# A change to a kernel

A Trainium2 kernel in raw Bass. Each change is traced through the code before it is run; then its result is given, and at the end why.

## The inputs

From the reference program:

~~~python
kernel_name = 'mk_xattn_ffn_d4_seqx_r8_7ae67a'
~~~

The reference program's inputs, by name, type and shape:

~~~text
x: float32 [8, 256, 128]
ctx_1024: float32 [8, 256, 128]
fside_BxSxS2_0: float32 [8, 256, 256]
mask_BxSxS2_bk0: bool [8, 256, 256]
mask_Bx1xSxS2_ik1: int32 [8, 1, 256, 256]
mask_Bx1xSxS2_if1: int32 [8, 1, 256, 256]
L0_xattn_position_bias: float32 [16, 256, 256]
L0_xattn_Wq: float32 [1024, 128]
L0_xattn_Wk: float32 [1024, 128]
L0_xattn_Wv: float32 [1024, 128]
L0_xattn_Wo: float32 [128, 1024]
L0_ffn_keys: float32 [16, 128]
L0_ffn_w1: float32 [16, 512, 128]
L0_ffn_b1: float32 [16, 512]
L0_ffn_w2: float32 [16, 128, 512]
L0_ffn_b2: float32 [16, 128]
L0_ffn_rw: float32 [16, 128]
L0_ffn_rb: float32 [16]
L1_xattn_Wq: float32 [128, 128]
L1_xattn_bq: float32 [128]
L1_xattn_Wk: float32 [128, 128]
L1_xattn_bk: float32 [128]
L1_xattn_Wv: float32 [128, 128]
L1_xattn_bv: float32 [128]
L1_xattn_Wo: float32 [128, 128]
L1_xattn_bo: float32 [128]
L1_ffn_gate_w: float32 [8, 128]
L1_ffn_lb_bias: float32 [8]
L1_ffn_expert_gate_w: float32 [8, 64, 128]
L1_ffn_expert_up_w: float32 [8, 64, 128]
L1_ffn_expert_down_w: float32 [8, 128, 64]
L1_ffn_shared_gate_w: float32 [128, 128]
L1_ffn_shared_up_w: float32 [128, 128]
L1_ffn_shared_down_w: float32 [128, 128]
L2_ffn_gate_w: float32 [16, 128]
L2_ffn_w1: float32 [16, 64, 128]
L2_ffn_w2: float32 [16, 128, 64]
L2_ffn_sfc1: float32 [256, 128]
L2_ffn_sfc2: float32 [256, 128]
L2_ffn_sfc3: float32 [128, 256]
L3_xattn_Wq: float32 [128, 128]
L3_xattn_bq: float32 [128]
L3_xattn_Wk: float32 [128, 128]
L3_xattn_bk: float32 [128]
L3_xattn_Wv: float32 [128, 128]
L3_xattn_bv: float32 [128]
L3_xattn_Wo: float32 [128, 128]
L3_xattn_bo: float32 [128]
L3_ffn_fast_b: float32 [16, 16]
L3_ffn_w_fc: float32 [512, 128]
L3_ffn_w_proj: float32 [128, 512]
L3_ffn_u: float32 [512, 16]
L3_ffn_v: float32 [16, 128]
L3_ffn_gate: float32 []
~~~

## The kernel

This version passes the check below. Parts that the changes do not touch are left out, as marked.

~~~python
from collections import namedtuple
from contextlib import ExitStack
from itertools import product
import numpy as np
import concourse.bass as bass
from concourse import mybir
F32 = mybir.dt.float32
F16 = mybir.dt.float16
BF16 = mybir.dt.bfloat16
I32 = mybir.dt.int32
U32 = mybir.dt.uint32
U8 = mybir.dt.uint8
ALU = mybir.AluOpType
ACT = mybir.ActivationFunctionType
AX = mybir.AxisListType
P = 128
B = 8
S = 256
SB = S // P
D = 128
TILES = B * SB
CHUNK = 512
CT = CHUNK // P
CHUNKS = B * S // CHUNK
H = 16
HG = 4
# ... lines 27 to 31 left out
E1, I1 = 8, 64
E2, I2 = 16, 64
# ... lines 34 to 42 left out
    base = (np.arange(0, DH, 2) + 0.4 * DH) / (1.4 * DH)
    scale = base[None, :] ** (pos / 512.0)[:, None]
# ... lines 45 to 48 left out
    turn = []
# ... lines 50 to 55 left out
    turn = np.stack(turn).reshape(4, SB, P, D).transpose(2, 0, 1, 3)
# ... lines 57 to 62 left out
    expert = (np.arange(EMAX)[:, None, None] == 2 * np.arange(EMAX // 2)[None, :, None] + p[None, None, :] // 64)
# ... lines 64 to 66 left out
    at = np.broadcast_to(np.arange(EMAX, dtype=float), (P, EMAX))
# ... lines 68 to 73 left out
    def __init__(self, eng, sem):
        self.eng, self.sem, self.base, self.n = eng, sem, 0, 0
    def step(self, ins):
        ins.then_inc(self.sem, 1)
        self.n += 1
        return self
    def settle(self):
        self.eng.wait_ge(self.sem, self.base + self.n)
    def turn(self, i, per, first=0):
        self.start, self.per = self.base + self.n, per
        self.base, self.n = i * per + (self.start - first * per), 0
    def turned(self, turns):
        assert self.n == self.per, (self.n, self.per)
        self.base, self.n = self.start + turns * self.per, 0
def wait(eng, sem, value):
    if isinstance(value, int) and value <= 0:
        return
    eng.wait_ge(sem, value)
# ... lines 92 to 94 left out
def build(nc, io, out, upto=99):
    ctx = ExitStack()
    with ctx:
        def sem(name):
            return ctx.enter_context(nc.semaphore(name))
        psum = ctx.enter_context(nc.psum_tensor("bank", [P, 8 * 512], F32))
        bank = [psum[:, k * 512:(k + 1) * 512] for k in range(8)]
        width = 53100
        sbuf = ctx.enter_context(nc.sbuf_tensor("sbuf", [P, width], F32))
        top = [0]
        def take(shape, dt=F32):
# ... lines 106 to 113 left out
            if len(shape) == 3:
                flat = flat.rearrange("p (a b c) -> p a b c", b=shape[1], c=shape[2])
            return flat
        x = take([TILES, D])
        xn_t = take([B * S])
        eye = take([P])
        eye16 = take([P], BF16)
        ones = take([P])
        drop = take([2 * HG, P], BF16)
# ... lines 123 to 128 stand in the diff
        var = take([TILES])
        rstd = take([TILES])
        xn_part = [take([SB, D]) for _ in range(2)]
        near = {name: take(shape) for name, shape in (("keys_t", [EMAX]), ("rw_t", [EMAX]), ("rb", [EMAX]), ("b2", [D]), ("at", [EMAX]))}
        g0, g0b, key2 = (take([EMAX]) for _ in range(3))
        phases = top[0]
        top[0] = 36800
        far = {}
# ... lines 137 to 151 left out
        far_in = sem("far_in")
# ... lines 153 to 158 left out
        FAR_LOADS = len(far)
        x_done = sem("x_done")
        x_steps = [0]
        programs = {"sync": [], "gpsimd": [], "scalar": [], "vector": [], "tensor": []}
        dve_chain = sem("dve_chain")
        chains = {}
        def dve(eng):
            if "v" not in chains:
                chains["v"] = Chain(eng, dve_chain)
            return chains["v"]
# ... lines 169 to 184 left out
        nrm_xn = sem("nrm_xn")
        nrm_turned = sem("nrm_turned")
        nrm_xt = sem("nrm_xt")
        g_const = sem("g_const")
        g_psum = sem("g_psum")
        g_val = sem("g_val")
        g_exp = sem("g_exp")
        g_ready = sem("g_ready")
        g_turned = sem("g_turned")
        g_t = sem("g_t")
        norms = [0]
        count = {"const": 0, "psum": 0, "val": 0, "exp": 0, "ready": 0, "turned": 0}
        top[0] = phases
        gates = take([TILES, EMAX])
        small_gates = take([TILES, EMAX])
        gates_t = take([B * S])
        logits = take([TILES, EMAX])
        top8 = take([TILES, 8])
        index = take([TILES, 8], U32)
        indexf = take([TILES, 8])
        wk = take([TILES, 8])
        wsum = take([TILES])
        wrec = take([TILES])
        hit = take([TILES, EMAX])
        hitw = take([TILES, EMAX])
        assert top[0] <= phases + 4096
        chosen = take([TILES, EMAX])
        sums = take([2 * E1])
        wmean = take([4])
        expert1 = take([E1 // 2, P])
        xn = take([TILES, D])
        body = top[0]
        class Norm:
            def __init__(self, turned=True, whole=False):
                self.base = B * norms[0]
                norms[0] += 1
                self.whole = whole
                self.tbase = B * turns[0]
                turns[0] += turned
            def ready(self, k):
                return self.tbase + k + 1
# ... lines 226 to 237 left out
            def power(self, g, a, b):
                at = slice(SB * a, SB * b)
                g.wait_ge(nrm_dve, self.base + b)
                g.tensor_tensor(rstd[:, at], var[:, at], half[:, at], ALU.pow).then_inc(nrm_rstd, b - a)
# ... lines 242 to 261 left out
            def turn(self, pe, a, b, to):
                pe.wait_ge(nrm_xn, self.base + b)
                for k in range(a, b):
                    for j in range(SB):
                        at = ((k - a) * SB + j) * P
                        last = pe.transpose(to[:, at:at + P], self.tile(k)[:, j, :], eye)
                last.then_inc(nrm_turned, b - a)
            def copy(self, act, a, b, src):
                act.wait_ge(nrm_turned, self.tbase + b)
                act.activation(xn_t[:, a * S:b * S], src[:, 0:(b - a) * S], ACT.Copy).then_inc(nrm_xt, b - a)
        turns = [0]
        def norm(need_t=True):
            nm = Norm(need_t, True)
            at_x = x_steps[0]
            def vector(v):
                wait(v, x_done, at_x)
                nm.stats(v, 0, B)
                for k in range(CHUNKS):
                    nm.scale(v, 2 * k, 2 * k + 2)
            def pool(g):
                nm.power(g, 0, B)
            def tensor(pe):
                for k in range(CHUNKS):
                    if k >= 2:
                        pe.wait_ge(nrm_xt, nm.ready(2 * k - 3))
                    nm.turn(pe, 2 * k, 2 * k + 2, bank[k % 2])
            def scalar(act):
                for k in range(CHUNKS):
                    nm.copy(act, 2 * k, 2 * k + 2, bank[k % 2])
            programs["vector"].append(vector)
            programs["gpsimd"].append(pool)
            if need_t:
                programs["tensor"].append(tensor)
                programs["scalar"].append(scalar)
            return nm
        def gate(layer, nm):
# ... lines 298 to 306 left out
            def wide(col):
                return col.unsqueeze(2).to_broadcast([P, TILES, E])
# ... lines 309 to 314 left out
                    c.step(v.tensor_tensor(L, got, far["lb1"].unsqueeze(1).to_broadcast([P, TILES, E]), ALU.add))
# ... lines 316 to 361 left out
                    v.tensor_scalar(expert1[0:E], far["expert"][0:E, 0:E // 2, :], wmean[0:E, 2:3], None, ALU.mult)\
# ... lines 363 to 377 left out
            def tensor(pe):
# ... lines 379 to 391 left out
                for k in range(CHUNKS):
                    for j in range(CT):
                        last = pe.transpose(bank[4 + k][0:E, j * P:(j + 1) * P], source[:, CT * k + j, 0:E], eye)
                    last.then_inc(g_turned, 1)
            programs["vector"].append(vector)
# ... lines 397 to 403 stand in the diff
            s = {k: sem(L + k) for k in (
# ... lines 405 to 427 left out
            HW = 2 * S
            JOBS, QK = 5, 4
            PER_BATCH, AHEAD = PAIRS, 3
            EXPS = 4
            S_BANK, W_BANK, O_BANK, PR, TR = (0, 1), (2, 3), (4, 5), 6, 7
# ... lines 433 to 435 left out
            VW = GROUPS * (HG * 32 + DH)
# ... lines 437 to 481 left out
            def pool(g):
                def split_(b, k):
# ... lines 484 to 490 left out
                    g.tensor_tensor((qs, ks)[kind][b % 2][:, 2 * pair:2 * pair + 2, :],
                                    x32[:, n, :].rearrange("p (a b) -> p a b", b=S),
                                    high[:, n, :].rearrange("p (a b) -> p a b", b=S), ALU.add).then_inc(s["halved"], 1)
# ... lines 494 to 499 stand in the diff
                    if b == 0:
# ... lines 501 to 560 left out
                def mix(Q, part):
# ... lines 562 to 567 left out
                    for m in range(SB):
                        for j in range(HG):
# ... lines 570 to 572 left out
                            last = pe.matmul(bank[O_BANK[b % 2]][32 * j:32 * j + 32, part * S:part * S + S], lhs,
                                             exps[:, (2 * Q + j // 2) % EXPS, at:at + S], start=g == part == m == 0,
                                             stop=g == GROUPS - 1 and m == SB - 1, skip_group_check=True)
# ... lines 576 to 581 stand in the diff
                        pe.wait_ge(x_done, x0 + b)
# ... lines 583 to 599 left out
                        maxima(0)
# ... lines 601 to 606 stand in the diff
                        scores(u + AHEAD)
                    if u >= 2:
# ... lines 609 to 618 stand in the diff
                act.wait_ge(s["ready"], 3)
                def project(b, k):
                    act.wait_ge(s["projected"], b * JOBS + k + 1)
                    src = job_bank(b, k)
# ... lines 623 to 653 left out
                for u in range(B * PER_BATCH):
                    b, n = divmod(u, PER_BATCH)
                    if masked and n % 2 and u // 2 + 1 < B * GROUPS:
                        maxima(u // 2 + 1)
# ... lines 658 to 665 stand in the diff
                c.step(v.memset(parts, 0.0)).settle()
                c.step(v.memset(part_of[:, :, :, 2], -LIFT)).settle()
                v.tensor_scalar(bqs, bq, DH ** -0.5, None, ALU.mult).then_inc(s["ready"], 1)
# ... lines 669 to 683 left out
            def vector(v):
# ... lines 685 to 687 left out
                def scores(u):
                    v.wait_ge(s["scored"], u + 1)
                    at = slice(2 * (u % 2), 2 * (u % 2) + 2)
                    v.tensor_reduce(row_max[:, (u // 2) % 2, :, at].rearrange("p m j -> p j m"),
                                    s_pair.rearrange("p (j m c) -> p j m c", j=2, c=S), AX.X, ALU.max).then_inc(s["maxed"], 1)
# ... lines 693 to 696 left out
                    v.tensor_scalar(part_of[:, :, :, 0], rm, FLOOR, None, ALU.max).then_inc(s["cut"], 1)
# ... lines 698 to 728 left out
                for u in range(B * PER_BATCH):
# ... lines 730 to 732 left out
                    if u + AHEAD < B * PER_BATCH:
                        scores(u + AHEAD)
                        if (u + AHEAD) % 2:
# ... lines 736 to 747 stand in the diff
                ahead["masks"] = lambda v, k: masks(v, 0, k)
# ... lines 749 to 753 left out
        def wide_attention(nm, after, lead):
# ... lines 755 to 781 left out
            HW = 2 * S
            VS = DH0 + 2
            JOBS, QK, NP, AHEAD, BEHIND = 12, 8, PAIRS, 3, 2
# ... lines 785 to 1190 left out
                    v.tensor_scalar(part_of[:, :, :, 0], rm, FLOOR, None, ALU.max).then_inc(s["cut"], 1)
# ... lines 1192 to 1267 left out
        def experts0(nm, after, ahead):
# ... lines 1269 to 1292 left out
            LOW_AHEAD, ADDED_AHEAD = 4, 2
# ... lines 1294 to 1297 left out
            HT = TILES // 2
# ... lines 1299 to 1320 left out
            def halves(g, k):
                c = slice(k * CHUNK, (k + 1) * CHUNK)
                if k == 0:
                    g.sem_inc(s["low"], LOW_AHEAD)
                g.wait_ge(nrm_xt, nm.ready(2 * k + 1))
                g.tensor_copy(x16[:, 0, c], xn_t[:, c]).then_inc(s["x16"], 1)
                g.wait_ge(s["x16"], 2 * k + 1)
# ... lines 1328 to 1333 stand in the diff
                v.scalar_tensor_tensor(w1_16[p][:, 1, :], w1[p], SCALE, w1_16[p][:, 0, :], ALU.mult, ALU.subtract)
                v.scalar_tensor_tensor(w2_16[p][:, 1, :], w2[p], SCALE, w2_16[p][:, 0, :], ALU.mult, ALU.subtract)\
                 .then_inc(s["w16"], 1)
            def wide(col):
                return col.unsqueeze(2).to_broadcast([P, HT, E0])
# ... lines 1339 to 1357 left out
                    v.tensor_tensor(L, got, g0b.unsqueeze(1).to_broadcast([P, HT, E0]), ALU.add).then_inc(s["val"], 1)
# ... lines 1359 to 1378 left out
            def exps(act, h):
                T = slice(HT * h, HT * h + HT)
                act.wait_ge(s["val"], 2 * h + 2)
                act.activation(wk[:, T, 0:K], wk[:, T, 0:K], ACT.Exp).then_inc(s["exp"], 1)
# ... lines 1383 to 1397 left out
                v.tensor_scalar(small_gates[:, T, :], G, 1 / SCALE, None, ALU.mult).then_inc(s["gates"], 1)
# ... lines 1399 to 1533 left out
            def vector(v):
                c = dve(v)
                def adds(i, n, x_at):
# ... lines 1537 to 1539 left out
                    for j in range(CT):
                        t = CT * k + j
                        last = v.scalar_tensor_tensor(x[:, t, :], bank[4 + n % 2][:, j * P:(j + 1) * P],
                                                      small_gates[:, t, bass.ds(i * 2 + p, 1)], x[:, t, :],
                                                      ALU.mult, ALU.add)
# ... lines 1545 to 1551 stand in the diff
                    if p == 0 and k % 2 == 0:
                        v.wait_ge(s["gates"], k // 2 + 1)
                    adds(0, n, at)
                    at += 1
                    if p:
                        v.wait_ge(s["bias2"], k + 1)
                        xs = x[:, CT * k:CT * k + CT, :]
# ... lines 1559 to 1585 left out
            def append_programs():
                assert x_steps[0] == x0
                x_steps[0] += E0 * CHUNKS + CHUNKS
                programs["sync"].append(sync)
                programs["gpsimd"].append(pool)
                programs["tensor"].append(tensor)
# ... lines 1592 to 1597 stand in the diff
                "acted",
                "hidden",
# ... lines 1600 to 1603 left out
            x0 = x_steps[0]
# ... lines 1605 to 1612 left out
            if layer == 3:
# ... lines 1614 to 1623 left out
                wg, wd = fc_t, proj_t
            else:
                wg, wu, wd = (far[f"w{c}{layer}"] for c in "gud")
                spread = expert1 if layer == 1 else far["expert"]
                SCALE = 2.0 ** 8
# ... lines 1629 to 1637 stand in the diff
                    c = slice(k * CHUNK, (k + 1) * CHUNK)
                    g.tensor_copy(x16[:, 0, c], xn_t[:, c]).then_inc(s["x16"], 1)
                    g.wait_ge(s["x16"], 2 * k + 1)
                    g.tensor_tensor(x16[:, 1, c], xn_t[:, c], x16[:, 0, c], ALU.subtract).then_inc(s["x16"], 1)
            def split_operands(v, c):
                for w, to in ((wg, wg16), (wu, wu16)):
# ... lines 1644 to 1658 stand in the diff
            def gated(t):
                return t < routed
            def tensor(pe):
                pe.sem_inc(s["down"], K)
# ... lines 1663 to 1679 left out
                with pe.Fori(0, CHUNKS // 2) as i:
                    def inner(u):
# ... lines 1682 to 1687 left out
                        else:
                            tu = t - (routed if layer == 2 else 0)
                            for b0, w16, at in ((0, wg16, t), (2, wu16, tu)):
                                if b0 and not up_of(t):
                                    continue
                                for k, (w, xk) in enumerate(((0, 0), (0, 1), (1, 0))):
# ... lines 1694 to 1702 stand in the diff
                        pe.wait_ge(s["hidden"], i * 2 * NT + u + 1 + K)
                        if t == 0:
                            pe.wait_ge(x_done, i * 2 + x0)
                        for j in range(CT):
                            last = pe.matmul(bank[6 + p][:, j * P:(j + 1) * P], hid[:, u % K, j * P:(j + 1) * P],
                                             wd[:, t, :], start=t == 0 and j == 0, stop=t == NT - 1,
                                             skip_group_check=True)
# ... lines 1710 to 1715 left out
            def scalar(act):
                with act.Fori(0, CHUNKS // 2) as i:
                    for u in range(2 * NT):
                        act.wait_ge(s["inner"], i * 2 * NT + u + 1)
                        act.wait_ge(s["hidden"], i * 2 * NT + u + 1)
                        act.activation(acted[:, u % K, :], bank[u % 2][:, :], ACT.Relu if layer == 3 else ACT.Silu,
                                       scale=1.0 if layer == 3 else 1 / SCALE)\
                           .then_inc(s["acted"], 1)
            def vector(v):
                c = dve(v)
                v.sem_inc(s["hidden"], K)
# ... lines 1727 to 1751 left out
                    v.scalar_tensor_tensor(fc_t, bank[1][:, :], far["gate"][:, 0:1], tern, ALU.mult, ALU.add)\
# ... lines 1753 to 1776 left out
            def add(v, i, p):
                v.wait_ge(s["down"], i * 2 * NT + (p + 1) * NT + K)
                xs = x[:, bass.ds((i * 2 + p) * CT, CT), :]
                v.tensor_tensor(xs, bank[6 + p][:, :].rearrange("p (t d) -> p t d", d=D), xs, ALU.add).then_inc(x_done, 1)
# ... lines 1781 to 1788 left out
            if layer < 3:
# ... lines 1790 to 1796 stand in the diff
                "ready",
# ... lines 1798 to 1809 left out
            LOADS = 4
# ... lines 1811 to 1818 stand in the diff
            turn_a = take([2, SB, D])
# ... lines 1820 to 1833 stand in the diff
                tb = turn_b[:, k].rearrange("p t (n two) -> p t n two", two=2)
                sn = turn[:, 2 * k + 1].rearrange("p t (n two) -> p t n two", two=2)
                eng.tensor_tensor(turn_a[:, k], src, turn[:, 2 * k], ALU.mult)
                eng.tensor_tensor(tb[:, :, :, 0], pair[:, :, :, 1], sn[:, :, :, 0], ALU.mult)
                return eng.tensor_tensor(tb[:, :, :, 1], pair[:, :, :, 0], sn[:, :, :, 1], ALU.mult)
# ... lines 1839 to 1861 stand in the diff
                    pe.wait_ge(s["keys"], 2 * b + 2)
                    wait(pe, s["spread"], b)
# ... lines 1864 to 1927 left out
            def scalar(act):
# ... lines 1929 to 1936 left out
                for b in range(B):
# ... lines 1938 to 1950 left out
                    last.then_inc(s["valued"], 1)
# ... lines 1952 to 1966 stand in the diff
                    n = H // 2 * SB
# ... lines 1968 to 1970 left out
                def state(b):
                    v.wait_ge(s["state"], b + 1)
                    wait(v, s["output"], b - 1)
                    v.tensor_tensor(kept[b % 2], bank[5][:, 0:3 * P].rearrange("p (k d) -> p k d", d=P),
                                    far["block"].unsqueeze(1).to_broadcast([P, 3, P]), ALU.mult).then_inc(s["kept"], 1)
                def add(b):
# ... lines 1977 to 1984 stand in the diff
                        add(b - 1)
# ... lines 1986 to 1995 stand in the diff
        def sublayers():
            first, second, third = Norm(), Norm(), Norm()
            ahead = {}
            lead = experts0(second, third, ahead)
            wide_attention(first, second, lead)
# ... lines 2001 to 2012 stand in the diff
            yield
# ... lines 2014 to 2018 left out
        for n, _ in enumerate(sublayers()):
# ... lines 2020 to 2112 left out
~~~

## The check

Each version is built for the chip and then run in the instruction-level simulator with its race detector on. The run must end, and the outputs must be finite and agree with the reference within bounds. A version can fail by a data race, a semaphore race, a deadlock, NaN or inf, wrong values, a read of memory that it has not written, or a refusal by the build. The simulator fills memory that was never written with NaN and refuses most reads of bytes that still belong to an earlier tile.

## Change 1, to the kernel above

~~~diff
--- before.py
+++ after.py
@@ -123,6 +123,7 @@
         split = take([2])
         half = take([TILES])
         drop_col = take([2 * HG])
+        scale_col = take([8])
         warm = take([8])
         stats = take([TILES, 6])
         mv = take([TILES, 2])
@@ -397,7 +398,112 @@
             programs["scalar"].append(scalar)
             programs["tensor"].append(tensor)
             return base["turned"] + CHUNKS
-        def narrow_attention(layer, nm, late=(), ahead=None):
+        class Gate:
+            PARTS = ((0, 12), (12, TILES))
+            CHOSEN = 3
+            def __init__(self, layer, nm):
+                self.layer, self.nm = layer, nm
+                self.E = (0, E1, E2)[layer]
+                self.weights = (None, far["gate1"], far["gate2"])[layer]
+                self.base = dict(count)
+                parts = len(self.PARTS)
+                count["psum"] += parts + (layer == 1)
+                count["val"] += 2 * parts
+                count["exp"] += parts
+                count["ready"] += parts + (layer == 1)
+                count["turned"] += CHUNKS
+            def logits(self, pe, h, to):
+                a, z = self.PARTS[h]
+                E = self.E
+                pe.wait_ge(nrm_xt, self.nm.ready(z // SB - 1))
+                for t in range(a, z):
+                    last = pe.matmul(to[:, (t - a) * E:(t - a + 1) * E], xn_t[:, t * P:(t + 1) * P], self.weights[:, 0:E],
+                                     start=True, stop=True)
+                last.then_inc(g_psum, 1)
+            def read(self, eng, h):
+                eng.wait_ge(g_val, self.base["val"] + 2 * h + 1)
+            def scores(self, v, h, src):
+                c = dve(v)
+                a, z = self.PARTS[h]
+                E, T, n = self.E, slice(a, z), z - a
+                L = logits[:, T, 0:E]
+                got = src[:, 0:n * E].rearrange("p (t e) -> p t e", e=E)
+                v.wait_ge(g_psum, self.base["psum"] + h + 1)
+                v.tensor_tensor(L, got, far["lb1"].unsqueeze(1).to_broadcast([P, n, E]), ALU.add).then_inc(g_val, 1)
+                self.read(v, h)
+                v.tensor_scalar(hit[:, T, 0:E], L, -1.0, None, ALU.mult).then_inc(g_val, 1)
+            def exps(self, act, h):
+                a, z = self.PARTS[h]
+                act.wait_ge(g_val, self.base["val"] + 2 * h + 2)
+                act.activation(hitw[:, a:z, 0:self.E], hit[:, a:z, 0:self.E], ACT.Exp).then_inc(g_exp, 1)
+            def top(self, v, h):
+                c = dve(v)
+                a, z = self.PARTS[h]
+                W = hitw[:, a:z, 0:self.E]
+                v.wait_ge(g_exp, self.base["exp"] + h + 1)
+                c.step(v.tensor_scalar(W, W, 1.0, None, ALU.add)).settle()
+                c.step(v.reciprocal(logits[:, a:z, 0:self.E], W)).settle()
+                for t in range(a, z):
+                    last = v.max(top8[:, t, :], logits[:, t, 0:self.E])
+                c.step(last)
+            def places(self, v, a, z):
+                c = dve(v)
+                c.settle()
+                for t in range(a, z):
+                    last = v.max_index(index[:, t, :], top8[:, t, :], logits[:, t, 0:self.E])
+                c.step(last)
+            def choose(self, v, h):
+                c = dve(v)
+                a, z = self.PARTS[h]
+                E, T, n, K = self.E, slice(a, z), z - a, 2
+                def wide(col):
+                    return col.unsqueeze(2).to_broadcast([P, n, E])
+                c.settle()
+                c.step(v.tensor_copy(indexf[:, T, :], index[:, T, :]))
+                c.step(v.tensor_tensor(wsum[:, T], top8[:, T, 0], top8[:, T, 1], ALU.add)).settle()
+                c.step(v.tensor_scalar(wsum[:, T], wsum[:, T], 1e-8, None, ALU.add)).settle()
+                c.step(v.reciprocal(wrec[:, T], wsum[:, T])).settle()
+                w = wk[:, T, 0:K]
+                c.step(v.tensor_tensor(w, top8[:, T, 0:K], wrec[:, T].unsqueeze(2).to_broadcast([P, n, K]), ALU.mult))
+                c.settle()
+                G, C, Hh, Hw = gates[:, T, 0:E], chosen[:, T, 0:E], hit[:, T, 0:E], hitw[:, T, 0:E]
+                slots = near["at"][:, 0:E].unsqueeze(1).to_broadcast([P, n, E])
+                c.step(v.tensor_tensor(C, slots, wide(indexf[:, T, 0]), ALU.is_equal))
+                c.step(v.tensor_tensor(Hh, slots, wide(indexf[:, T, 1]), ALU.is_equal)).settle()
+                c.step(v.tensor_tensor(G, C, wide(wk[:, T, 0]), ALU.mult))
+                c.step(v.tensor_tensor(Hw, Hh, wide(wk[:, T, 1]), ALU.mult)).settle()
+                c.step(v.tensor_tensor(G, G, Hw, ALU.add))
+                v.tensor_tensor(C, C, Hh, ALU.add).then_inc(g_ready, 1)
+                v.wait_ge(g_ready, self.base["ready"] + h + 1)
+                c.settle()
+            def totals(self, v):
+                E = self.E
+                dve(v).step(v.tensor_reduce(sums[:, 0:E], gates[:, :, 0:E].rearrange("p t e -> p e t"), AX.X, ALU.add))
+                v.tensor_reduce(sums[:, E:2 * E], chosen[:, :, 0:E].rearrange("p t e -> p e t"), AX.X, ALU.add)\
+                 .then_inc(g_ready, 1)
+                dve(v).settle()
+            def total(self, pe, to):
+                E = self.E
+                pe.wait_ge(g_ready, self.base["ready"] + 3)
+                pe.matmul(to[0:E, 0:1], sums[:, 0:E], ones[:, 0:1], start=True, stop=True)
+                pe.matmul(to[0:E, 1:2], sums[:, E:2 * E], ones[:, 0:1], start=True, stop=True).then_inc(g_psum, 1)
+            def mean(self, v, src):
+                c = dve(v)
+                E = self.E
+                v.wait_ge(g_psum, self.base["psum"] + 3)
+                c.step(v.tensor_scalar(wmean[0:E, 0:1], src[0:E, 1:2], 1.0, None, ALU.max)).settle()
+                c.step(v.reciprocal(wmean[0:E, 1:2], wmean[0:E, 0:1])).settle()
+                c.step(v.tensor_tensor(wmean[0:E, 2:3], src[0:E, 0:1], wmean[0:E, 1:2], ALU.mult)).settle()
+            def turn(self, pe, k, to):
+                pe.wait_ge(g_ready, self.base["ready"] + (1 if k < self.CHOSEN else 2))
+                for j in range(CT):
+                    last = pe.transpose(to[0:self.E, j * P:(j + 1) * P], chosen[:, CT * k + j, 0:self.E], eye)
+                last.then_inc(g_turned, 1)
+            def turned(self, eng, k):
+                eng.wait_ge(g_turned, self.base["turned"] + k + 1)
+            def ready(self, eng, k):
+                eng.wait_ge(g_t, self.base["turned"] + k + 1)
+        def narrow_attention(layer, nm, late=(), ahead=None, after=None, lead=None):
             early = ahead is not None
             masked = layer == 1
             L = f"n{layer}_"
@@ -494,6 +600,17 @@
                 for b in range(B):
                     for k in range(QK):
                         split_(b, k)
+                    if after and b == 1:
+                        lead.weights(g)
+                    if after and b >= 2:
+                        after.power(g, b - 2, b - 1)
+                    if after and b >= 3:
+                        lead.halves(g, b - 3)
+                if after:
+                    lead.halves(g, B - 3)
+                    for b in (B - 2, B - 1):
+                        after.power(g, b, b + 1)
+                        lead.halves(g, b)
             def tensor(pe):
                 pe.wait_ge(far_in, 16 * FAR_LOADS)
                 def project(b, k):
@@ -576,6 +693,8 @@
                     last.then_inc(s["mixed"], 1)
                 def out(b):
                     pe.wait_ge(s["normed"], b + 1)
+                    if after and b == B - 2:
+                        lead.gate.read(pe, 0)
                     if b + 2 < B:
                         pe.wait_ge(s["evacuated"], (b + 2) * JOBS + JOBS)
                     elif b:
@@ -601,6 +720,10 @@
                 for u in range(B * PER_BATCH):
                     b, n = divmod(u, PER_BATCH)
                     weigh(u)
+                    if after and b >= 2 and n == 2:
+                        after.turn(pe, b - 2, b - 1, bank[TR])
+                    if after and b >= 2 and n == 3:
+                        pe.wait_ge(nrm_xt, after.ready(b - 2))
                     if n % 2 and u // 2 + 1 < B * GROUPS:
                         maxima(u // 2 + 1)
                     if u + AHEAD < B * PER_BATCH:
@@ -609,10 +732,15 @@
                         mix(u // 2 - 1, n % 2)
                     if b + 1 < B and n < JOBS:
                         project(b + 1, n)
+                    if after and b == B - 1 and n == 3:
+                        pe.wait_ge(x_done, x0 + B - 2)
+                        lead.gate.logits(pe, 0, bank[PR])
                     if b and n == 5:
                         out(b - 1)
                 for part in range(2):
                     mix(B * GROUPS - 1, part)
+                if after:
+                    after.turn(pe, B - 2, B - 1, bank[TR])
                 out(B - 1)
             def scalar(act):
                 act.wait_ge(far_in, 16 * FAR_LOADS)
@@ -658,8 +786,13 @@
                     expo(u)
                     if not masked and n % 2 and u // 2 + 1 < B * GROUPS:
                         maxima(u // 2 + 1)
+                    if after and b >= 2 and n == 2:
+                        after.copy(act, b - 2, b - 1, bank[TR])
                     if b + 1 < B and n < JOBS:
                         project(b + 1, n)
+                if after:
+                    lead.gate.exps(act, 0)
+                    after.copy(act, B - 2, B - 1, bank[TR])
             def first(v):
                 c = dve(v)
                 v.wait_ge(far_in, 16 * FAR_LOADS)
@@ -736,12 +869,29 @@
                             cut((u + AHEAD) // 2)
                     if masked and b + 1 < B and n in (4, 6):
                         masks(v, b + 1, n // 2 - 2)
+                    if after and b >= 2 and n == 1:
+                        after.scale(v, b - 2, b - 1)
                     if b and n == 2:
                         norm_out(b - 1)
                     if b and n == 6:
                         out(b - 1)
+                    if after and b and n == 7:
+                        v.wait_ge(x_done, x0 + b)
+                        after.stats(v, b - 1, b)
+                    if after and b == B - 1 and n == 4:
+                        lead.gate.scores(v, 0, bank[PR])
+                if after:
+                    after.scale(v, B - 2, B - 1)
+                    lead.gate.top(v, 0)
                 norm_out(B - 1)
+                if after:
+                    lead.gate.places(v, 0, 8)
                 out(B - 1)
+                if after:
+                    v.wait_ge(x_done, x0 + B)
+                    after.stats(v, B - 1, B)
+                    lead.gate.places(v, 8, 12)
+                    after.scale(v, B - 1, B)
             if early:
                 ahead["sync"] = lambda sp: loads(sp, 0)
                 ahead["first"] = first
@@ -1328,6 +1478,8 @@
                 g.tensor_tensor(x16[:, 1, c], xn_t[:, c], x16[:, 0, c], ALU.subtract).then_inc(s["x16"], 1)
             def split(v, i, p):
                 c = dve(v)
+                if isinstance(i, int) and i == p == 0:
+                    v.sem_inc(s["added"], ADDED_AHEAD)
                 v.wait_ge(w_in[p], i * 48 + 48)
                 v.tensor_scalar(w1_16[p][:, 0, :], w1[p], SCALE, None, ALU.mult)
                 c.step(v.tensor_scalar(w2_16[p][:, 0, :], w2[p], SCALE, None, ALU.mult)).settle()
@@ -1545,7 +1697,6 @@
                     last.then_inc(x_done, 1)
                     v.wait_ge(x_done, x_at + 1)
                     v.sem_inc(s["added"], 1)
-                v.sem_inc(s["added"], ADDED_AHEAD)
                 at = x0
                 for n in range(2 * CHUNKS):
                     p, k = divmod(n, CHUNKS)
@@ -1592,6 +1743,190 @@
                 programs["scalar"].append(scalar)
                 programs["vector"].append(vector)
             return Lead(load, bias, halves, split, logits0, logits_read, choose, exps, weigh, up, gelu, append_programs)
+        FeedLead = namedtuple("FeedLead", "gate weights halves programs")
+        def routed_feed_forward(layer, nm, after, ahead):
+            s = {k: sem(f"f{layer}_" + k) for k in (
+                "inner",
+                "acted",
+                "hidden",
+                "down",
+                "x16",
+                "w16",
+                "spread",
+            )}
+            x0 = x_steps[0] + B
+            E, NT = E1, 5
+            routed = E // 2
+            SCALE = 2.0 ** 8
+            LAG = 2
+            RING = 4
+            gate = Gate(layer, nm)
+            inners = [(c, routed) for c in range(CHUNKS)] + [(c, t) for c in range(CHUNKS) for t in range(routed)]
+            downs = [(c, t) for c in range(CHUNKS) for t in [routed] + list(range(routed))]
+            inner_no = {ct: k for k, ct in enumerate(inners)}
+            down_no = {ct: k for k, ct in enumerate(downs)}
+            wg, wu, wd, spread = far["wg1"], far["wu1"], far["wd1"], far["expert"]
+            top[0] = 32064
+            x16 = take([2, B * S], F16)
+            wg16, wu16 = take([2, NT * P], F16), take([2, NT * P], F16)
+            spread16 = take([routed * P], F16)
+            gates16 = take([B * S], F16)
+            assert top[0] <= 36800
+            top[0] = body
+            acted = take([RING, CHUNK])
+            hid = take([CHUNKS + RING, CHUNK])
+            assert top[0] <= 18752
+            HIGH, LOW, ROWS = slice(0, E), slice(32, 32 + E), 64
+            PASSES = ((0, 0), (0, 1), (1, 0))
+            SPREADS, DOWNS, LOGITS, TOTALS, TURNED = (4, 5), (6, 7), 5, 7, 7
+            def slot(m):
+                return m if m < CHUNKS else CHUNKS + m % RING
+            def weights(g):
+                g.memset(spread16[0:ROWS], 0.0)
+                g.memset(gates16[0:ROWS], 0.0).then_inc(s["w16"], 1)
+                g.memset(scale_col, SCALE).then_inc(s["w16"], 1)
+                g.wait_ge(s["w16"], 2)
+                at = 2
+                for w, to in ((wg, wg16), (wu, wu16)):
+                    flat = w.rearrange("p t c -> p (t c)")
+                    g.tensor_tensor(flat, flat, scale_col[:, 0:1].to_broadcast([P, NT * P]), ALU.mult).then_inc(s["w16"], 1)
+                    g.wait_ge(s["w16"], at + 1)
+                    g.tensor_copy(to[:, 0, :], flat).then_inc(s["w16"], 1)
+                    g.wait_ge(s["w16"], at + 2)
+                    g.tensor_tensor(to[:, 1, :], flat, to[:, 0, :], ALU.subtract).then_inc(s["w16"], 1)
+                    at += 3
+            WEIGHTS = 8
+            def halves(g, k):
+                cols = slice(k * S, (k + 1) * S)
+                g.wait_ge(nrm_xt, nm.ready(k))
+                g.tensor_copy(x16[:, 0, cols], xn_t[:, cols]).then_inc(s["x16"], 1)
+                g.wait_ge(s["x16"], 2 * k + 1)
+                g.tensor_tensor(x16[:, 1, cols], xn_t[:, cols], x16[:, 0, cols], ALU.subtract).then_inc(s["x16"], 1)
+            def tensor(pe):
+                def inner(m):
+                    c, t = inners[m]
+                    if m < CHUNKS:
+                        pe.wait_ge(s["x16"], 4 * c + 4)
+                    if m == 0:
+                        pe.wait_ge(s["w16"], WEIGHTS)
+                    if m >= 2:
+                        pe.wait_ge(s["hidden"], m - 1)
+                    if t < routed:
+                        gate.ready(pe, c)
+                        pe.wait_ge(s["spread"], 1)
+                    cols = slice(c * CHUNK, (c + 1) * CHUNK)
+                    for b0, w16 in ((0, wg16), (2, wu16)):
+                        for k, (w, xk) in enumerate(PASSES):
+                            last = pe.matmul(bank[b0 + m % 2][:, :], w16[:, w, t * P:(t + 1) * P], x16[:, xk, cols],
+                                             start=k == 0, stop=k == 2)
+                    if t < routed:
+                        last = pe.matmul(bank[SPREADS[m % 2]][:, :], spread16[0:ROWS, t * P:(t + 1) * P],
+                                         gates16[0:ROWS, cols], start=True, stop=True)
+                    last.then_inc(s["inner"], 1)
+                def down(d):
+                    c, t = downs[d]
+                    m = inner_no[c, t]
+                    pe.wait_ge(s["hidden"], m + 1)
+                    first = t == routed
+                    if first and c >= 1:
+                        pe.wait_ge(x_done, x0 + c - 1)
+                    for j in range(CT):
+                        last = pe.matmul(bank[DOWNS[c % 2]][:, j * P:(j + 1) * P], hid[:, slot(m), j * P:(j + 1) * P],
+                                         wd[:, t, :], start=first and j == 0, stop=t == routed - 1, skip_group_check=True)
+                    last.then_inc(s["down"], 1)
+                for m in range(2):
+                    inner(m)
+                pe.wait_ge(nrm_xt, nm.ready(B - 2))
+                nm.turn(pe, B - 1, B, bank[TURNED])
+                gate.logits(pe, 1, bank[LOGITS])
+                for k in range(CHUNKS - 1):
+                    if k == 1:
+                        gate.read(pe, 1)
+                    if k >= 2:
+                        gate.ready(pe, k - 2)
+                    gate.turn(pe, k, bank[SPREADS[k % 2]])
+                gate.total(pe, bank[TOTALS])
+                gate.ready(pe, 1)
+                gate.turn(pe, CHUNKS - 1, bank[SPREADS[(CHUNKS - 1) % 2]])
+                for m in range(2, CHUNKS):
+                    inner(m)
+                d = 0
+                for m in range(CHUNKS, len(inners) + LAG):
+                    if m < len(inners):
+                        inner(m)
+                    while d < len(downs) and inner_no[downs[d]] <= m - LAG:
+                        down(d)
+                        d += 1
+            def scalar(act):
+                nm.copy(act, B - 1, B, bank[TURNED])
+                gate.exps(act, 1)
+                for k in range(CHUNKS):
+                    gate.turned(act, k)
+                    src = bank[SPREADS[k % 2]][0:E, :]
+                    cols = slice(k * CHUNK, (k + 1) * CHUNK)
+                    act.activation(gates16[HIGH, cols], src, ACT.Copy)
+                    act.activation(gates16[LOW, cols], src, ACT.Copy).then_inc(g_t, 1)
+                for m in range(len(inners)):
+                    act.wait_ge(s["inner"], m + 1)
+                    wait(act, s["hidden"], m - RING + 1)
+                    act.activation(acted[:, m % RING, :], bank[m % 2][:, :], ACT.Silu, scale=1 / SCALE).then_inc(s["acted"], 1)
+            def vector(v):
+                c = dve(v)
+                def hidden(m):
+                    chunk, t = inners[m]
+                    v.wait_ge(s["acted"], m + 1)
+                    if m >= CHUNKS + RING:
+                        v.wait_ge(s["down"], down_no[inners[m - RING]] + 1)
+                    a, h = acted[:, m % RING, :], hid[:, slot(m), :]
+                    last = v.scalar_tensor_tensor(h, bank[2 + m % 2][:, :], 1 / SCALE, a, ALU.mult, ALU.mult)
+                    if t < routed:
+                        c.step(last).settle()
+                        last = v.tensor_tensor(h, h, bank[SPREADS[m % 2]][:, :], ALU.mult)
+                    last.then_inc(s["hidden"], 1)
+                def add(k):
+                    v.wait_ge(s["down"], (k + 1) * NT)
+                    xs = x[:, k * CT:(k + 1) * CT, :]
+                    v.tensor_tensor(xs, bank[DOWNS[k % 2]][:, :].rearrange("p (t d) -> p t d", d=D), xs, ALU.add)\
+                     .then_inc(x_done, 1)
+                    v.wait_ge(x_done, x0 + k + 1)
+                    after.stats(v, 2 * k, 2 * k + 2)
+                gate.choose(v, 0)
+                gate.scores(v, 1, bank[LOGITS])
+                gate.top(v, 1)
+                gate.places(v, 12, TILES)
+                gate.choose(v, 1)
+                gate.totals(v)
+                for m in range(2):
+                    hidden(m)
+                gate.mean(v, bank[TOTALS])
+                flat = spread[0:E, 0:routed, :].rearrange("p t c -> p (t c)")
+                c.step(v.tensor_scalar(spread16[HIGH], flat, wmean[0:E, 2:3], None, ALU.mult)).settle()
+                v.scalar_tensor_tensor(spread16[LOW], flat, wmean[0:E, 2:3], spread16[HIGH], ALU.mult, ALU.subtract)\
+                 .then_inc(s["spread"], 1)
+                for m in range(2, len(inners)):
+                    hidden(m)
+                    k = (m - CHUNKS - LAG - 1) // routed - 1
+                    if (m - CHUNKS - LAG - 1) % routed == 0 and k >= 0:
+                        add(k)
+                    if (m - CHUNKS - LAG - 1) % routed == 2 and k >= 0:
+                        after.scale(v, 2 * k, 2 * k + 2)
+                        ahead["rotate"](v, k)
+                add(CHUNKS - 1)
+                after.scale(v, B - 2, B)
+            def pool(g):
+                ahead["zeros"](g)
+                for k in range(CHUNKS):
+                    for b in (2 * k, 2 * k + 1):
+                        ahead["keys"](g, b)
+                    after.power(g, 2 * k, 2 * k + 2)
+            def append_programs():
+                assert x_steps[0] == x0
+                x_steps[0] += CHUNKS
+                programs["tensor"].append(tensor)
+                programs["scalar"].append(scalar)
+                programs["vector"].append(vector)
+                programs["gpsimd"].append(pool)
+            return FeedLead(gate, weights, halves, append_programs)
         def feed_forward(layer, nm, waits):
             s = {k: sem(f"f{layer}_" + k) for k in (
                 "inner",
@@ -1629,9 +1964,9 @@
                 NU = wu.shape[1]
                 x16 = take([2, B * S], F16)
                 wg16, wu16 = take([2, NT * P], F16), take([2, NU * P], F16)
-                spread16 = take([2, routed * P], F16)
-                gates16 = take([2, B * S], F16)
-                SPREAD_PASSES = ((0, 0), (1, 0)) if layer == 1 else ((0, 0), (0, 1))
+                spread16 = take([routed * P], F16)
+                gates16 = take([B * S], F16)
+                HIGH, LOW, ROWS = slice(0, E), slice(32, 32 + E), 64
             def pool(g):
                 g.wait_ge(nrm_xt, nm.ready(B - 1))
                 for k in range(CHUNKS):
@@ -1644,15 +1979,20 @@
                     flat = w.rearrange("p t c -> p (t c)")
                     c.step(v.tensor_scalar(to[:, 0, :], flat, SCALE, None, ALU.mult)).settle()
                     v.scalar_tensor_tensor(to[:, 1, :], flat, SCALE, to[:, 0, :], ALU.mult, ALU.subtract)
+                v.memset(spread16[0:ROWS], 0.0)
+                c.step(v.memset(gates16[0:ROWS], 0.0)).settle()
                 for q, n in waits:
                     v.wait_ge(q, n)
                 flat = spread[0:E, 0:routed, :].rearrange("p t c -> p (t c)")
-                c.step(v.tensor_copy(spread16[0:E, 0, :], flat))
-                c.step(v.tensor_copy(gates16[0:E, 0, :], gates_t[0:E, :])).settle()
+                gt = gates_t[0:E, :]
+                c.step(v.tensor_copy(spread16[HIGH], flat))
+                c.step(v.tensor_copy(gates16[HIGH], gt)).settle()
                 if layer == 1:
-                    last = v.tensor_tensor(spread16[0:E, 1, :], flat, spread16[0:E, 0, :], ALU.subtract)
+                    v.tensor_copy(gates16[LOW], gt)
+                    last = v.tensor_tensor(spread16[LOW], flat, spread16[HIGH], ALU.subtract)
                 else:
-                    last = v.tensor_tensor(gates16[0:E, 1, :], gates_t[0:E, :], gates16[0:E, 0, :], ALU.subtract)
+                    v.tensor_copy(spread16[LOW], flat)
+                    last = v.tensor_tensor(gates16[LOW], gt, gates16[HIGH], ALU.subtract)
                 last.then_inc(s["w16"], 1)
             def up_of(t):
                 return layer == 1 or (layer == 2 and t >= routed)
@@ -1694,9 +2034,8 @@
                                     last = pe.matmul(bank[b0 + u % 2][:, :], w16[:, w, at * P:(at + 1) * P],
                                                      x16[:, xk, cols], start=k == 0, stop=k == 2)
                         if gated(t):
-                            for k, (w, gk) in enumerate(SPREAD_PASSES):
-                                last = pe.matmul(bank[4 + u % 2][:, :], spread16[0:E, w, t * P:(t + 1) * P],
-                                                 gates16[0:E, gk, cols], start=k == 0, stop=k == 1)
+                            last = pe.matmul(bank[4 + u % 2][:, :], spread16[0:ROWS, t * P:(t + 1) * P],
+                                             gates16[0:ROWS, cols], start=True, stop=True)
                         last.then_inc(s["inner"], 1)
                     def down(u):
                         p, t = divmod(u, NT)
@@ -1790,7 +2129,7 @@
                 programs["gpsimd"].append(pool)
             if layer == 3:
                 programs["sync"].append(sync)
-        def retention(nm):
+        def retention(nm, ahead):
             s = {k: sem("r_" + k) for k in (
                 "rotated",
                 "keys",
@@ -1811,8 +2150,8 @@
             c_in = [sem(f"r_c_in{k}") for k in range(LOADS)]
             x0 = x_steps[0]
             x_steps[0] += B
-            top[0] = body
             C = P // 2
+            top[0] = 18752
             tok = take([TILES, D])
             key = take([TILES, D])
             query = [take([SB, D]) for _ in range(2)]
@@ -1820,14 +2159,16 @@
             turn_b = take([2, SB, D])
             VW = HG * (GROUPS * 32 + DH)
             val = [take([SB, VW]) for _ in range(2)]
+            q_t = [take([S]) for _ in range(2)]
+            q_own = [take([HG, S]) for _ in range(2)]
+            kept = [take([3, P]) for _ in range(2)]
+            assert top[0] <= 32064
+            top[0] = body
             out_t = take([SB, 2, C])
             k_t = [take([S]) for _ in range(2)]
-            q_t = [take([S]) for _ in range(2)]
-            q_own = [take([HG, S]) for _ in range(2)]
             prob = [take([H // 2, SB, C]) for _ in range(4)]
+            assert top[0] <= 18752
             scored = psum[:, 0:GROUPS * 512].rearrange("p (g j t c) -> p g j t c", j=HG, t=SB, c=C)
-            kept = [take([3, P]) for _ in range(2)]
-            assert top[0] <= 36800
             turn = far["turn"].rearrange("p (k t d) -> p k t d", k=4, d=D)
             def rotated(eng, src, k):
                 pair = src.rearrange("p t (n two) -> p t n two", two=2)
@@ -1839,23 +2180,22 @@
             def out_at(half):
                 return bank[6 + half][:, 0:SB * C]
             def sync(sp):
-                wait(sp, x_done, x0)
+                wait(sp, x_done, x0 - CHUNKS)
                 per = TILES // LOADS
                 for k in range(LOADS):
                     sp.dma_start(tok[:, k * per:k * per + per], io["ctx"][:, k * per:k * per + per, :])\
                       .then_inc(c_in[k], 16)
-            def pool(g):
-                g.wait_ge(x_done, x0)
+            def zeros(g):
+                g.wait_ge(x_done, x0 - CHUNKS)
                 for p in range(2):
                     g.memset(val[p], 0.0).then_inc(s["ready"], 1)
-                g.wait_ge(far_in, 16 * FAR_LOADS)
-                for b in range(B):
-                    at = slice(b * SB, (b + 1) * SB)
-                    g.wait_ge(c_in[b * SB * LOADS // TILES], 16)
-                    wait(g, s["keys"], 2 * b)
-                    rotated(g, tok[:, at, :], 1).then_inc(s["keys"], 1)
-                    g.wait_ge(s["keys"], 2 * b + 1)
-                    g.tensor_tensor(key[:, at, :], turn_a[:, 1], turn_b[:, 1], ALU.add).then_inc(s["keys"], 1)
+            def keys(g, b):
+                at = slice(b * SB, (b + 1) * SB)
+                g.wait_ge(c_in[b * SB * LOADS // TILES], 16)
+                wait(g, s["keys"], 2 * b)
+                rotated(g, tok[:, at, :], 1).then_inc(s["keys"], 1)
+                g.wait_ge(s["keys"], 2 * b + 1)
+                g.tensor_tensor(key[:, at, :], turn_a[:, 1], turn_b[:, 1], ALU.add).then_inc(s["keys"], 1)
             def tensor(pe):
                 def turn_pe(b):
                     pe.wait_ge(s["rotated"], b + 1)
@@ -1952,15 +2292,15 @@
                     if b:
                         gather(b - 1)
                 gather(B - 1)
+            def rotate(v, b):
+                c = dve(v)
+                v.wait_ge(nrm_xn, nm.base + b + 1)
+                wait(v, s["turned"], b - 1)
+                wait(v, s["rotated"], b)
+                c.step(rotated(v, xn[:, b * SB:(b + 1) * SB, :], 0)).settle()
+                v.tensor_tensor(query[b % 2], turn_a[:, 0], turn_b[:, 0], ALU.add).then_inc(s["rotated"], 1)
             def vector(v):
                 c = dve(v)
-                v.wait_ge(far_in, 16 * FAR_LOADS)
-                v.wait_ge(nrm_xn, nm.base + B)
-                def rotate(b):
-                    wait(v, s["turned"], b - 1)
-                    wait(v, s["rotated"], b)
-                    c.step(rotated(v, xn[:, b * SB:(b + 1) * SB, :], 0)).settle()
-                    v.tensor_tensor(query[b % 2], turn_a[:, 0], turn_b[:, 0], ALU.add).then_inc(s["rotated"], 1)
                 def mask(b, k):
                     v.wait_ge(s["scored"], 2 * b + k + 1)
                     wait(v, s["mixed"], 2 * (b - 2) + k + 1)
@@ -1977,8 +2317,6 @@
                     v.wait_ge(s["back"], b + 1)
                     xs = x[:, b * SB:(b + 1) * SB, :]
                     v.tensor_tensor(xs, bank[6][:, S:2 * S].rearrange("p (t d) -> p t d", d=D), xs, ALU.add)                     .then_inc(x_done, 1)
-                rotate(0)
-                rotate(1)
                 for b in range(B):
                     mask(b, 0)
                     if b:
@@ -1986,10 +2324,13 @@
                     mask(b, 1)
                     state(b)
                     if b + 2 < B:
-                        rotate(b + 2)
+                        rotate(v, b + 2)
                 add(B - 1)
+            def rotate_first(v, k):
+                if k in (1, 2):
+                    rotate(v, k - 1)
+            ahead["zeros"], ahead["keys"], ahead["rotate"] = zeros, keys, rotate_first
             programs["sync"].append(sync)
-            programs["gpsimd"].append(pool)
             programs["tensor"].append(tensor)
             programs["scalar"].append(scalar)
             programs["vector"].append(vector)
@@ -2001,12 +2342,14 @@
             lead.programs()
             yield
             yield
-            narrow_attention(1, third, late=((4, 6, 1), (6, 8, 4)), ahead=ahead)
+            fourth, fifth = Norm(), Norm(False, True)
+            beside = {}
+            lead = routed_feed_forward(1, fourth, fifth, beside)
+            narrow_attention(1, third, late=((4, 6, 1), (6, 8, 4)), ahead=ahead, after=fourth, lead=lead)
             yield
-            nm = norm()
-            feed_forward(1, nm, [(g_t, gate(1, nm)), (g_const, 1)])
+            lead.programs()
             yield
-            retention(norm(need_t=False))
+            retention(fifth, beside)
             yield
             nm = norm()
             feed_forward(2, nm, [(g_t, gate(2, nm))])
~~~

### Trace

1. Hunks in order.
 - `scale_col = take([8])` adds 8 words below `phases`.
 - `Gate` splits layer 1's gating into tiles 0..11 and 12..15, using `g_psum`, `g_val`, `g_exp`, `g_ready`, `g_turned`, `g_t`.
 - `narrow_attention` gains `after`/`lead`: pool power, weights and halves; PE turns in bank `TR`=7 and logits in bank `PR`=6; scalar copies; DVE stats and scale.
 - The inc of `s["added"]` moves into `split`.
 - `routed_feed_forward` is new: `x16`, `wg16`, `wu16`, `spread16`, `gates16` at 32064; `acted`, `hid` at `body`; all eight banks.
 - `feed_forward` packs the spread operands into 64 rows with one matmul.
 - `retention` moves buffers to 18752 and hands `zeros`, `keys`, `rotate` to the feed-forward; its own pool program and `rotate(0)`, `rotate(1)` go.
 - `sublayers` makes `fourth`, `fifth = Norm(), Norm(False, True)` and wires them.

2. Space at `body`. Words before `phases`: 2048+2048+128+64+128+512+8+16+8+8+8+96+32+16+16 = 5136. Then `xn_part` 512, `near` 192, `g0`.. 48 give 5888, with `EMAX` taken as 16. The gate buffers add 3872, and `chosen`, `sums`, `wmean`, `expert1`, `xn` add 2840, so `body` = 12600. `acted` 2048 + `hid` 4096 end at 18744, at most 18752: 8 words (32 bytes) remain. The assert holds, `take`'s padding to 8 words counted. The region at 32064 takes 2048+1280+256+1024 = 4608, ending at 36672, at most 36800.

3. `Gate` counts. `g_psum`: two `logits` plus `total` = 3. `g_val`: two per part = 4. `g_exp` 2. `g_ready`: two `choose` plus `totals` = 3. `g_turned` and `g_t` 4 each. The constructor's counts match. The method named `logits` does not hide the buffer, because a method body skips class scope.

4. Pool weights. `w16` gets 1 (`gates16`), 1 (`scale_col`), then 3 per weight: 8 = `WEIGHTS`. Waits are 2, 3, 4 and 6, 7; each covers the write that is read next. `scale_col` is written before its read. All operands are SBUF, legal for GpSimd.

5. Does `after.turn` into bank 7 at n=2 meet a live reader? `maxima` and `job_bank` bodies are left out, so the bank's other users are not printed. The wait `nrm_xt, after.ready(b - 2)` at n=3 does protect writes that follow it. The question stays open on unseen lines. The logits in bank 6 at b=7, n=3 wait `x_done, x0 + 6`, and `out(6)` waits `lead.gate.read(pe, 0)`, given by DVE at n=4. No cycle shows.

6. Feed-forward banks. At m=4 PE writes bank 4 after `gate.ready(pe, 0)`, while chunk 2's transpose also used bank 4. Could the scalar still be reading it? `pe.wait_ge(s["hidden"], 3)` needs `hidden(2)`, which needs `acted` 3, which the scalar issues after all four gate copies. ScalarE's queue is FIFO (the Trainium skill, TensorE page), and `acted` follows those copies. Closed. Turn k=1 on bank 5 waits `gate.read(pe, 1)`; k=2 waits `ready(0)`; k=3 waits `ready(1)`.

7. The `hid` ring. `slot(8)` = 4, last used by m=4. `hidden(8)` waits down number `down_no[(0,0)]+1` = 2. That down is issued after `inner(6)`, and `inner(7)` needs only `hidden` 6. No cycle. `down(2,4)` waits `x_done` x0+1, from `add(0)` after `hidden(11)`. Good.

8. The DVE loop, with real numbers. `CHUNKS` = 8*256/512 = 4; `E1` = 8, so `routed` = 4; `LAG` = 2. `inners` has 4 + 16 = 20 entries, so m runs 2..19. With r = m-7 and `k = r // 4 - 1`:
 - r%4==0: m=7 gives k=-1; m=11 gives k=0; m=15 gives k=1; m=19 gives k=2. These are `add(0)`, `add(1)`, `add(2)`; `add(CHUNKS - 1)` after the loop is `add(3)`. All four chunks are added.
 - r%4==2: m=9 gives k=-1; m=13 gives k=0; m=17 gives k=1; k=2 would need m=21. The loop stops at 19.

9. Is k=2 handled elsewhere? After the loop stand only `add(CHUNKS - 1)` and `after.scale(v, B - 2, B)`, that is tiles 6 and 7. So `after.scale(v, 4, 6)` is never issued, and neither is `ahead["rotate"](v, 2)`.

10. What depends on it? `rotate_first` acts for `k in (1, 2)`: k=1 gives `rotate(v, 0)` and k=2 should give `rotate(v, 1)`. Only `rotate(v, 0)` is issued, so `s["rotated"]` stands at 1. The old `rotate(0)` and `rotate(1)` at the head of retention's `vector` are removed. Its loop issues `rotate(v, b + 2)`, starting at 2, where `wait(v, s["rotated"], b)` asks for 2. The only printed increment is the one inside `rotate`, on this same DVE queue. DVE cannot pass it, whatever the order elsewhere. PE's `turn_pe(1)` also asks for `rotated` 2, so it cannot pass either.

11. A second shortage: `rotate` waits `nrm_xn, nm.base + b + 1`. Scales of 2+2+2 batches supply 6 of 8, so a rotation of batch 6 would ask for 7 and stall too. Even without waits, `xn` for batches 4 and 5 would be stale.

12. Remaining places. In retention, `turn_a[:, 1]` (pool) and `turn_a[:, 0]` (DVE) are disjoint. Retention's upper block ends near 29888 words if `DH`=8, below 32064. The packed `feed_forward` for layer 2 zeroes 64 rows and fills 0..15 and 32..47 with spread equal in both halves and gates as high plus residual, so the sum over K is right. `split` increments `added` once, if `split(v, 0, 0)` is called once; those calls are left out.

13. Weighing. The bank 7 question rests on unseen lines and is only possible. The missing third `rotate`/`scale` turn is certain on every schedule: with `rotated` at 1, DVE waits for 2 and its own later instruction is the sole source. The forecast is that the run stops in retention with engines waiting for ever.

Verdict before the run: it deadlocks (chance of passing: 3 in 100).

### Result

The version deadlocked.

~~~text
DeadlockException: Deadlock detected!
simulate(): machine quiescent with 22 timeline(s) still parked — deadlock:
  core 0 I-1294: parked on SemWait { wait: SyncWait { sync_type: semaphore, id: 124, ant_name: Some("nrm_stats"), wait_mode: sem_ge_imm, wait_value: Some(48), wait_reg: None }, receive_overhead_ns: 8 }
  core 0 I-16588: parked on SemWait { wait: SyncWait { sync_type: semaphore, id: 206, ant_name: Some("r_rotated"), wait_mode: sem_ge_imm, wait_value: Some(2), wait_reg: None }, receive_overhead_ns: 12 }
  core 0 I-283: parked on SemWait { wait: SyncWait { sync_type: semaphore, id: 122, ant_name: Some("x_done"), wait_mode: sem_ge_imm, wait_value: Some(108), wait_reg: None }, receive_overhead_ns: 0 }
  core 0 I-3406: parked on SemWait { wait: SyncWait { sync_type: semaphore, id: 209, ant_name: Some("r_turned"), wait_mode: sem_ge_imm, wait_value: Some(2), wait_reg: None }, receive_overhead_ns: 8 }
[cut]
~~~

## Trying a fix

Steps 8 to 10 found this fault. The message, cut after four of its 22 timelines, parks I-16588 on `r_rotated` at 2, the value step 10 says is never reached. A repair must supply turn 2's `scale` and `rotate` after `add(2)`, before retention.

~~~diff
--- before.py
+++ after.py
@@ -1912,4 +1912,6 @@
                         after.scale(v, 2 * k, 2 * k + 2)
                         ahead["rotate"](v, k)
+                after.scale(v, B - 4, B - 2)
+                ahead["rotate"](v, CHUNKS - 2)
                 add(CHUNKS - 1)
                 after.scale(v, B - 2, B)
~~~

`add(2)` supplies the statistics for batches 4 and 5, and the pool's third `power` precedes the new `scale`. `rotate(v, 1)` then raises `rotated` to 2, and the scales now cover all 8 batches. `query` lies above 18752, clear of `acted` and `hid`. The risk is a fault that the stop hid: retention's first transposes may now precede `add(3)`, and their bank is not printed. A pass is likelier than not. Chance of passing: 80 in 100.

The patched version passed the check.

The pass confirms the fix. It does not single out the added `scale`, which no run tested alone; the patched version was not run on a chip. The patch cures the fault and takes back no line of the change. The body of `Norm.scale` is left out, so the try's order of `power` before `scale`, and the count of scaled batches in `nrm_xn`, rest on lines that are not printed. Two wordings need correcting. "A repair must supply" both "after `add(2)`, before retention" is too strict. The `scale` of batches 4 and 5 must follow `add(2)` and come before `rotate(v, 4)`, which stands inside retention's loop. `rotate(v, 1)` needs only batch 1 scaled and `rotate(v, 0)` done, and must come before `rotate(v, 2)`. "May now precede `add(3)`" was already possible for `turn_pe(0)`.

## Why change 1 failed

The rule comes from the code: a wait needs an increment that can be issued without passing that wait. Before the change, `rotate(0)` and `rotate(1)` stood ahead of retention's loop and a whole norm scaled all batches. A chip would hang too (not run), as the debugging page of the Trainium skill lists unsatisfiable semaphore waits as a cause.

The trace in hindsight. The trace's forecast was right, and by the real cause. Steps 8 to 10 decided it. One detail is false: step 9 reads `after.scale(v, B - 2, B)` as tiles 6 and 7. The arguments count batches, as `slice(SB * a, SB * b)` in `power` shows, so the call covers batches 6 and 7, which are tiles 12 to 15. The forecast does not rest on that, and step 11 counts in batches.

Step 11's second shortage, six of eight batches scaled, holds. The patched version does not have it, since the added `after.scale` makes eight. Step 5 left the other users of bank 7 open because of left-out lines, and step 12 did the same for the calls of `split`. The failing run does not settle them. The patched version's pass shows only that the checker objects to neither.

To carry over. When prologue work such as `rotate(0)`, `rotate(1)` and the per-chunk `scale` moves into a loop with a lag, list the trips at which each branch fires up to the loop's end. Then compare the calls and increments with what the later waits ask for.
